# A change to a kernel

A Trainium2 kernel in Tile for eight cores. Each change is traced through the code before it is run; then its result is given, and at the end why.

## The inputs

From the reference program:

~~~python
kernel_name = 'mk_xattn_ffn_d1_seqx_r2_6088c4'
~~~

The reference program's inputs, by name, type and shape, before any split over the cores:

~~~text
x: bfloat16 [2, 2048, 512]
ctx_1024: bfloat16 [2, 128, 512]
mask_Bx1xSxS2_fk0: bfloat16 [2, 1, 2048, 128]
L0_xattn_wq_w: bfloat16 [512, 512]
L0_xattn_wq_b: bfloat16 [512]
L0_xattn_wk_w: bfloat16 [512, 512]
L0_xattn_wk_b: bfloat16 [512]
L0_xattn_wv_w: bfloat16 [512, 512]
L0_xattn_wv_b: bfloat16 [512]
L0_xattn_wo_w: bfloat16 [512, 512]
L0_xattn_wo_b: bfloat16 [512]
L0_ffn_w_freq_real: bfloat16 [512, 512]
L0_ffn_w_freq_imag: bfloat16 [512, 512]
L0_ffn_bias: bfloat16 [512]
~~~

## The kernel

This version passes the check below.

~~~python
import numpy as np
import concourse.bass as bass
import concourse.tile as tile
from concourse import mybir
from concourse.kernels.custom_comms.operand import get_peer_info
from concourse.libnrt import PhysicalAddress, logical_to_physical_core_id
from concourse.masks import make_identity
BF = mybir.dt.bfloat16
F32 = mybir.dt.float32
ACT = mybir.ActivationFunctionType
ALU = mybir.AluOpType
ENG = mybir.EngineType
D = 512
H = 16
HD = 32
ROWS = 512
KEYS = 128
N_CORES = 8
TINY = 1e-33
SAFE = 60.0
WARM = 8
LOADS = (
    "x0", "cs", "x1", "x23", "wq", "bqk", "wk", "wr", "ms", "wv", "bo", "wi", "ft", "bf", "wo", "gt",
)
EPS = 1e-5
def input_shard_spec():
    rows = ("core_b", "hbm")
    return {
        "x": ("core_a", rows, None),
        "ctx_1024": ("core_a", None, None),
        "mask_Bx1xSxS2_fk0": ("core_a", None, rows, None),
    }
def _bf16(a):
    import jax.numpy as jnp
    return np.asarray(jnp.asarray(a.astype(np.float32)).astype(jnp.bfloat16))
def _tables():
    k = np.arange(D)
    ang = 2.0 * np.pi * ((k[:, None] * k[None, :]) % D) / D
    C, S = np.cos(ang), np.sin(ang)
    f = np.zeros((4, 128, 2, 2, 192))
    g = np.zeros((2, 128, 4, 512))
    for nb in range(4):
        for par in range(2):
            n = slice(nb * 128 + par, nb * 128 + 128, 2)
            t = np.concatenate([S[:256, n], C[:256, n], -S[:256, n]], axis=1)
            f[nb, :, :, par] = t.reshape(2, 128, 192).transpose(1, 0, 2)
    for jh in range(2):
        j = slice(jh * 256, jh * 256 + 256)
        t = np.concatenate([C[:, j], -S[:, j]], axis=1) / D
        g[jh] = t.reshape(4, 128, 512).transpose(1, 0, 2)
    return _bf16(f), _bf16(g)
ORDER = [
    "st0:DVE", "st1:DVE", "rs0", "xh0:DVE", "xt0", "st2:DVE", "st3:DVE", "pb", "ct", "pbe:DVE",
    "rs1", "xe0:ACT", "q0", "rs2", "xh2:DVE", "q0e:DVE", "xh1:Pool", "xt2", "cte:ACT", "rs3",
    "xe2:DVE", "xh3:Pool", "xt1", "xe1:ACT", "fr0:Pool", "qq0:DVE", "k", "q1", "ke:DVE", "fr1:DVE",
    "s0", "mt", "kq:ACT", "q1e:DVE", "mte:DVE", "kn", "knm", "qq1:Pool", "s1", "e0", "nz0",
    "pa0:Pool", "e1", "xt3", "xe3:ACT", "v", "nz1", "ve:ACT", "pc0:DVE", "s2", "e2", "pb0:DVE",
    "fi1:Pool", "fi0:DVE", "q3", "q3e:ACT", "nz2", "s3", "q2", "e3", "pb1:DVE", "pc1:Pool",
    "pa1:DVE", "nz3", "q2e:ACT", "pc2:Pool", "pc3:Pool", "pv0", "qq3:ACT", "pa2:Pool", "u00", "u01",
    "pb2:DVE", "s4", "rc0", "xb1:Pool", "pv1", "qq2:ACT", "pb3:DVE", "nt0", "s5", "rc1", "pa3:DVE",
    "u10", "u11", "e4", "pv3", "e5", "nt1", "nz4", "ue0:ACT", "xb0:Pool", "pv2", "ue1:ACT", "s6",
    "a0", "nz5", "ae0:ACT", "pc5:Pool", "xb2:Pool", "rc3", "qn", "mb:DVE", "pa4:DVE", "qnm", "e6",
    "m", "rc2", "me:ACT", "ga", "pb4:Pool", "b0", "bd", "nt2", "nt3", "pc4:DVE", "pb5:Pool", "a1",
    "ae1:ACT", "x10", "fl", "s7", "c0", "b1", "ce0:ACT", "fle", "mo0", "e7", "pv4", "nm0", "nz6",
    "ag", "pa5:Pool", "vl", "x11", "xf0:Pool", "rc4", "sq0", "pa6:Pool", "pc6:Pool", "pv5",
    "pb6:Pool", "c1", "nt4", "rc5", "nt5", "nz7", "ce1:ACT", "l20", "if", "a2", "pc7:Pool",
    "pa7:DVE", "d0", "r20", "y00", "pb7:DVE", "ae2:ACT", "b2", "y01", "z01", "mo1", "nm1", "sq1",
    "i01", "x12", "pv6", "rc6", "nt6", "pv7", "c2", "ce2:ACT", "l21", "z00", "rc7", "xf1:Pool",
    "xb3:Pool", "r21", "d1", "nt7", "y10", "a3", "ae3:ACT", "i00", "mo2", "y11", "xf2:DVE", "b3",
    "nm2", "x13", "z10", "d2", "sq2", "o01", "l22", "z11", "r22", "o00", "i10", "i11", "o10", "y20",
    "z20", "o11", "i20", "y21", "c3", "ce3:ACT", "z21", "i21", "mo3", "o20", "o21", "d3",
    "xf3:Pool", "nm3", "sq3", "l23", "r23", "y30", "z30", "i30", "y31", "z31", "i31", "o30", "o31",
]
class Plan:
    def __init__(self):
        self.t = {}
    def add(self, name, eng, dur, deps=(), emit=None, at=None, take=None, give=(), alt=None):
        assert name not in self.t, name
        self.t[name] = dict(
            name=name, eng=eng, dur=dur, deps=list(deps), emit=emit, at=at, take=take,
            give=list(give), alt=alt,
        )
    def order(self):
        assert {e.split(":")[0] for e in ORDER} == set(self.t)
        return ORDER
def kernel(tc, ins, outs):
    nc = tc.nc
    x = ins["x"][:, :, :][0].rearrange("(p t) d -> p t d", t=4)
    ctx = ins["ctx_1024"][:, :, :][0]
    mask = ins["mask_Bx1xSxS2_fk0"][:, :, :, :][0, 0].rearrange("(p t) k -> p t k", t=4)
    out = outs[0][:, :, :].rearrange("b s d -> (b s) d")
    ftab_np, gtab_np = _tables()
    ftab = nc.inline_tensor(ftab_np, name="ftab")
    gtab = nc.inline_tensor(gtab_np, name="gtab")
    def wview(name):
        return ins[name][:, :].rearrange("(kb p) d -> p kb d", p=128)
    with (
        tc.tile_pool(name="const", bufs=1) as cp,
        tc.tile_pool(name="work", bufs=2) as wp,
        tc.tile_pool(name="small", bufs=4) as sp,
        tc.tile_pool(name="redo", bufs=1) as rp,
        tc.tile_pool(name="psc", bufs=2, space=bass.MemoryType.PSUM) as psc,
        tc.tile_pool(name="pctx", bufs=2, space=bass.MemoryType.PSUM) as pctx,
        tc.tile_pool(name="pgen", bufs=2, space=bass.MemoryType.PSUM) as pgen,
        tc.manual_schedule(
            engines={ENG.PE, ENG.Activation, ENG.DVE, ENG.Pool, ENG.SP}
        ),
    ):
        xs = cp.tile([128, 4, D], BF, name="xs")
        cs = cp.tile([128, D], BF, name="cs")
        bqk = cp.tile([8, 128], BF, name="bqk")
        wk = cp.tile([128, 4, D], BF, name="wk")
        wq = cp.tile([128, 4, D], BF, name="wq")
        ms = cp.tile([128, 4, KEYS], BF, name="ms")
        wv = cp.tile([128, 4, D], BF, name="wv")
        bv = cp.tile([1, D], BF, name="bv")
        wr = cp.tile([128, 4, D], BF, name="wr")
        wi = cp.tile([128, 4, D], BF, name="wi")
        bo = cp.tile([128, D], BF, name="bo")
        bf = cp.tile([128, D], BF, name="bf")
        ft = cp.tile([128, 2, 2, 192], BF, name="ft")
        gt = cp.tile([128, 4, 512], BF, name="gt")
        wo = cp.tile([128, 4, D], BF, name="wo")
        nc.scalar.preload_act_table_set("natural_log_exp_and_others")
        def load_freq(t, name):
            w = wview(name)
            nc.gpsimd.memset(t[0:1, 0], 0.0)
            nc.sync.dma_start(t[1:128, 0], w[1:128, 0])
            nc.sync.dma_start(t[:, 1:4], w[:, 1:4])
        pid = []
        def load(name):
            if name in ("x0", "x1"):
                t = int(name[1])
                nc.sync.dma_start(xs[:, t], x[:, t])
            elif name == "wq":
                nc.sync.dma_start(wq[:], wview("L0_xattn_wq_w"))
            elif name == "cs":
                nc.sync.dma_start(cs[:], ctx[:, :])
            elif name == "x23":
                nc.sync.dma_start(xs[:, 2:4], x[:, 2:4])
            elif name == "bqk":
                nc.sync.dma_start(bqk[0:4, :], ins["L0_xattn_wq_b"][:].rearrange("(a b) -> a b", b=128))
                nc.sync.dma_start(bqk[4:8, :], ins["L0_xattn_wk_b"][:].rearrange("(a b) -> a b", b=128))
            elif name == "wk":
                nc.sync.dma_start(wk[:], wview("L0_xattn_wk_w"))
            elif name == "ms":
                nc.sync.dma_start(ms[:], mask)
            elif name == "wv":
                nc.sync.dma_start(bv[:], ins["L0_xattn_wv_b"][:].rearrange("(a b) -> a b", a=1))
                nc.sync.dma_start(wv[:], wview("L0_xattn_wv_w"))
            elif name == "wr":
                load_freq(wr, "L0_ffn_w_freq_real")
            elif name == "wi":
                load_freq(wi, "L0_ffn_w_freq_imag")
            elif name == "ft":
                pid.append(nc.sync.partition_id())
                tab = ftab[:, :, :, :, :][bass.ds(pid[0] // 2, 1)]
                nc.sync.dma_start(ft[:], tab.rearrange("a p k r n -> (a p) k r n"))
            elif name == "gt":
                tab = gtab[:, :, :, :][bass.ds(pid[0] % 2, 1)]
                nc.sync.dma_start(gt[:], tab.rearrange("a p k n -> (a p) k n"))
            elif name == "bo":
                nc.sync.dma_start(bo[:], ins["L0_xattn_wo_b"][:].partition_broadcast(128))
            elif name == "bf":
                nc.sync.dma_start(bf[:], ins["L0_ffn_bias"][:].partition_broadcast(128))
            elif name == "wo":
                nc.sync.dma_start(wo[:], wview("L0_xattn_wo_w"))
        for name in LOADS:
            load(name)
        tiny = cp.tile([128, 128], BF, name="tiny")
        nc.vector.memset(tiny[:], TINY)
        epst = cp.tile([128, 1], F32, name="epst")
        nc.vector.memset(epst[:], EPS)
        mean_w = cp.tile([128, 1], BF, name="mean_w")
        nc.vector.memset(mean_w[:], -1.0 / D)
        one = cp.tile([1, 128], BF, name="one")
        nc.vector.memset(one[:], 1.0)
        va = cp.tile([128, H, HD + 1], BF, name="va")
        nc.vector.memset(va[:], 1.0)
        heads = cp.tile([128, 4, 128], BF, name="heads")
        nc.gpsimd.memset(heads[:], 0.0)
        for blk in range(4):
            for g in range(4):
                nc.gpsimd.memset(heads[g * 32 : g * 32 + 32, blk, blk * 4 + g : 128 : 16], 1.0)
        ones = cp.tile([128, 128], BF, name="ones")
        nc.vector.memset(ones[:], 1.0)
        ident = cp.tile([128, 128], BF, name="ident")
        make_identity(nc, ident[:])
        def keep_warm(n):
            w = psc.tile([128, 512], F32, name="warm", tag="sps")
            for _ in range(n):
                nc.tensor.matmul(
                    w[:], tiny[:], va[:].rearrange("p h d -> p (h d)")[:, 0:512],
                    start=True, stop=True,
                )
        def transposes(src, pool=pgen, tag="gen"):
            pt = pool.tile([128, len(src), 128], BF, name="pt", tag=tag)
            for i, s in enumerate(src):
                nc.tensor.transpose(pt[:, i], s, ident[:])
            return pt
        def blocks(ap):
            return [ap[:, i * 128 : (i + 1) * 128] for i in range(4)]
        def phys(logical):
            return PhysicalAddress.from_phys(logical_to_physical_core_id(logical))
        def engines(src, dst):
            return bin(get_peer_info(src, dst).peer_dma_mask).count("1")
        def sb(name, shape, dtype=BF):
            return cp.tile(shape, dtype, name=name)
        bT = sb("bT", [128, 8], F32)
        cT = sb("cT", [128, 4, KEYS])
        xh = sb("xh", [128, 4, D])
        xT = sb("xT", [128, 4, ROWS])
        qT = sb("qT", [128, 4, ROWS])
        kT = sb("kT", [128, 4, KEYS])
        mT = sb("mT", [128, 4, 128])
        xb = sb("xb", [128, 4, D], F32)
        ctl = sb("ctl", [128, 4, D])
        x1 = sb("x1", [128, 4, D])
        x1b = sb("x1b", [128, 4, D], F32)
        ys = {(t, h): sb(f"ys{t}{h}", [128, 2, D // 2]) for t in range(4) for h in range(2)}
        sdr = sb("sdr", [128, 2, 2, D])
        sdi = sb("sdi", [128, 2, 2, D])
        uT = sb("uT", [128, 4, 256])
        msl = sb("msl", [128, 256])
        qq = sb("qq", [128, 4, ROWS])
        kk = sb("kk", [128, 4, KEYS])
        mb = sb("mb", [128, 4, KEYS])
        peak = sb("peak", [128, 4], F32)
        unsafe = sb("unsafe", [128, 128])
        flag = sb("flag", [1, 2], F32)
        flag_i = sb("flag_i", [1, 1], mybir.dt.int32)
        mall = sb("mall", [128, N_CORES, 256])
        rx = sb("rx", [128, 4, 2, N_CORES - 1, D // 2])
        P = Plan()
        ps, tl = {}, {}
        def small(name):
            tl[name] = sp.tile([128, 1], F32, name=name, tag=name.rstrip("0123456789"))
            return tl[name]
        def copy_out(dst, src):
            def emit(eng):
                if eng == "ACT":
                    nc.scalar.copy(dst(), src())
                else:
                    nc.vector.tensor_copy(dst(), src())
            return emit
        def evac(name, src, dst, dep=None, act=478, dve=331, view=lambda ap: ap, first="ACT"):
            d = {"ACT": act, "DVE": dve}
            P.add(
                name, first, d[first], [dep or src],
                copy_out(dst, lambda: view(ps[src][:])), give=[src], alt=d,
            )
        def transpose_piece(name, src, pool=pgen, tag="gen"):
            def emit():
                ps[name] = transposes(src(), pool, tag)
            return emit
        P.add("ct", "PE", 430, emit=transpose_piece("ct", lambda: blocks(cs)), at="cs", take="gen")
        evac("cte", "ct", lambda: cT[:])
        def emit():
            ps["pb"] = pctx.tile([128, 8], BF, name="pb", tag="cps")
            nc.tensor.transpose(ps["pb"][:], bqk[:], ident[0:8, 0:8])
        P.add("pb", "PE", 60, emit=emit, at="bqk", take="cps")
        evac("pbe", "pb", lambda: bT[:], act=58, dve=70)
        def emit():
            ps["k"] = pgen.tile([128, 4, KEYS], F32, name="kps", tag="gen")
            for d in range(4):
                for k in range(4):
                    nc.tensor.matmul(
                        ps["k"][:, d], wk[:, k, d * 128 : (d + 1) * 128], cT[:, k],
                        start=(k == 0), stop=(k == 3),
                    )
        P.add("k", "PE", 986, ["cte"], emit, at="wk", take="gen")
        def add_bias(dst, src, b0, n, width):
            nc.vector.tensor_tensor(
                dst, src, bT[:, b0 : b0 + n].unsqueeze(2).broadcast_to([128, n, width]), ALU.add
            )
        def bias_evac(name, src, dst, b0, n, width, first):
            def emit(eng):
                if eng == "DVE":
                    add_bias(dst, ps[src][:], b0, n, width)
                else:
                    for i in range(n):
                        nc.scalar.activation(
                            dst[:, i], ps[src][:, i], ACT.Identity, bias=bT[:, b0 + i : b0 + i + 1]
                        )
            d = {"DVE": 602, "ACT": n * (144 + int(width * 0.833))}
            P.add(name, first, d[first], [src, "pbe"], emit, give=[src], alt=d)
        bias_evac("ke", "k", kT[:], 4, 4, KEYS, "DVE")
        def emit():
            ps["v"] = pgen.tile([128, D], F32, name="vps", tag="gen")
            for k in range(4):
                nc.tensor.matmul(ps["v"][:], cT[:, k], wv[:, k], start=(k == 0), stop=False)
            nc.tensor.matmul(ps["v"][:], one[:], bv[:], start=False, stop=True)
        P.add("v", "PE", 1310, ["cte"], emit, at="wv", take="gen")
        evac(
            "ve", "v", lambda: va[:, :, 0:HD], dve=602,
            view=lambda ap: ap.rearrange("p (h d) -> p h d", h=H),
        )
        P.add(
            "mt", "PE", 264, emit=transpose_piece("mt", lambda: [ms[:, t] for t in range(4)], pctx, "cps"),
            at="ms", take="cps",
        )
        evac("mte", "mt", lambda: mT[:])
        for t in range(4):
            def emit(eng, t=t):
                mv = tl["mv", t] = sp.tile([128, 2], F32, name="mv", tag="mv")
                if eng == "DVE":
                    st = sp.tile([128, 6], F32, name="st", tag="st")
                    nc.vector.bn_stats(st[:], xs[:, t])
                    nc.vector.bn_aggr(mv[:], st[:])
                else:
                    junk = wp.tile([128, D], BF, name="junk")
                    nc.scalar.activation(
                        junk[:], xs[:, t], ACT.Identity, scale=1.0 / D, accum_out=mv[:, 0:1]
                    )
                    shift = sp.tile([128, 1], F32, name="shift", tag="shift")
                    nc.scalar.mul(shift[:], mv[:, 0:1], -(D**-0.5))
                    nc.scalar.activation(
                        junk[:], xs[:, t], ACT.Square, scale=D**-0.5, bias=shift[:],
                        accum_out=mv[:, 1:2],
                    )
            P.add(
                f"st{t}", "DVE", 810, emit=emit, at=("x0", "x1", "x23", "x23")[t],
                alt={"DVE": 810, "ACT": 1750},
            )
            def emit(t=t):
                nc.scalar.activation(small(f"lnx{t}")[:], tl["mv", t][:, 1:2], ACT.Ln, bias=epst[:])
                nc.scalar.activation(small(f"rsx{t}")[:], tl[f"lnx{t}"][:], ACT.Exp, scale=-0.5)
            P.add(f"rs{t}", "ACT", 430, [f"st{t}"], emit)
            def emit(eng, t=t):
                (nc.vector if eng == "DVE" else nc.gpsimd).tensor_scalar(
                    xh[:, t], xs[:, t], tl["mv", t][:, 0:1], tl[f"rsx{t}"][:], ALU.subtract, ALU.mult
                )
            P.add(f"xh{t}", "DVE", 323, [f"rs{t}"], emit, alt={"DVE": 323, "Pool": 2043})
            P.add(
                f"xt{t}", "PE", 264, [f"xh{t}"],
                transpose_piece(f"xt{t}", lambda t=t: blocks(xh[:, t]), pctx, "cps"), take="cps",
            )
            evac(f"xe{t}", f"xt{t}", lambda t=t: xT[:, :, t * 128 : (t + 1) * 128])
        def q_piece(name, r0, n, blks):
            def emit():
                ps[name] = pgen.tile([128, len(blks), n], F32, name="qps", tag="gen")
                for i, db in enumerate(blks):
                    for k in range(4):
                        nc.tensor.matmul(
                            ps[name][:, i], wq[:, k, db * 128 : (db + 1) * 128], xT[:, k, r0 : r0 + n],
                            start=(k == 0), stop=(k == 3),
                        )
            P.add(
                name, "PE", 1050, [f"xe{t}" for t in range(r0 // 128, (r0 + n) // 128)], emit,
                at="wq", take="gen",
            )
        q_piece("q0", 0, 128, range(4))
        bias_evac("q0e", "q0", qT[:, :, 0:128], 0, 4, 128, "DVE")
        q_piece("q1", 128, 128, range(4))
        bias_evac("q1e", "q1", qT[:, :, 128:256], 0, 4, 128, "DVE")
        q_piece("q2", 256, 256, range(0, 2))
        bias_evac("q2e", "q2", qT[:, 0:2, 256:512], 0, 2, 256, "ACT")
        q_piece("q3", 256, 256, range(2, 4))
        bias_evac("q3e", "q3", qT[:, 2:4, 256:512], 2, 2, 256, "ACT")
        for t in range(4):
            P.add(
                f"xb{t}", "Pool", 1105, [], at="bo",
                emit=lambda eng, t=t: (nc.vector if eng == "DVE" else nc.gpsimd).tensor_tensor(
                    xb[:, t], xs[:, t], bo[:], ALU.add
                ),
                alt={"Pool": 1105, "DVE": 602},
            )
        for nm, w, sd in (("r", wr, sdr), ("i", wi, sdi)):
            for par, op in enumerate((ALU.add, ALU.subtract)):
                P.add(
                    f"f{nm}{par}", "DVE", 602, [], at="w" + nm,
                    emit=lambda eng, w=w, sd=sd, par=par, op=op: (
                        nc.vector if eng == "DVE" else nc.gpsimd
                    ).tensor_tensor(sd[:, par], w[:, 0:2], w[:, 2:4], op),
                    alt={"DVE": 602, "Pool": 2170},
                )
        for op in range(2):
            for o in range(2):
                def emit(op=op, o=o):
                    if o == 0:
                        ps[f"u{op}0"] = pgen.tile([128, 2, 2, 64, 2], F32, name="ups", tag="gen")
                    c = op * 2 + o
                    ob = slice(c * 128, (c + 1) * 128)
                    for par in range(2):
                        dst = ps[f"u{op}0"][:, o, :, :, par]
                        for k in range(2):
                            nc.tensor.matmul(
                                dst, sdr[:, par, k, ob], ft[:, k, par, 64:192],
                                start=(k == 0), stop=False,
                            )
                        for k in range(2):
                            nc.tensor.matmul(
                                dst, sdi[:, par, k, ob], ft[:, k, par, 0:128],
                                start=False, stop=(k == 1),
                            )
                deps = ["fr0", "fr1", "fi0", "fi1"] if o == 0 else [f"u{op}0"]
                P.add(
                    f"u{op}{o}", "PE", 470, deps, emit, at="ft", take="gen" if o == 0 else None
                )
            evac(
                f"ue{op}", f"u{op}0", lambda op=op: uT[:, op * 2 : op * 2 + 2], dep=f"u{op}1", dve=602,
                view=lambda ap: ap.rearrange("p o c n r -> p o (c n r)"),
            )
        def emit():
            ps["m"] = pgen.tile([128, 256], F32, name="mps", tag="gen")
            for o in range(4):
                nc.tensor.matmul(ps["m"][:], uT[:, o, 0:128], gt[:, o, 0:256], start=(o == 0), stop=False)
                nc.tensor.matmul(ps["m"][:], uT[:, o, 128:256], gt[:, o, 256:512], start=False, stop=(o == 3))
        P.add("m", "PE", 1048, ["ue0", "ue1"], emit, at="gt", take="gen")
        evac("me", "m", lambda: msl[:], act=264, dve=335)
        cc_of = []
        def emit():
            cc = cc_of[0]
            for arm in tc.SwitchCoreId([ENG.Pool], n=128):
                rank = arm.logical % N_CORES
                base = arm.logical - rank
                nrecv = 0
                for off in range(1, N_CORES):
                    to = phys(base + (rank + off) % N_CORES)
                    peer = get_peer_info(arm.pa, to)
                    cc.remote_dma(
                        mall[:, rank], msl[:], remote_sem=cc.sems[0],
                        pid=peer.peer_pid, routing_id=peer.peer_routing_id,
                        dma_engine_mask=peer.peer_dma_mask, local_sem=cc.sems[1],
                    )
                    nrecv += engines(to, arm.pa)
                nc.gpsimd.tensor_copy(mall[:, rank], msl[:])
                cc.wait_inc(cc.sems[0], nrecv, acquire=[mall[:]])
        P.add("ga", "Pool", 1000, ["me"], emit)
        P.add("ag", "AG", 3500, ["ga"])
        def square(name, src, dst, dep, n):
            def emit(eng):
                if eng == "ACT":
                    nc.scalar.activation(dst(), src(), ACT.Square)
                else:
                    e = nc.vector if eng == "DVE" else nc.gpsimd
                    e.tensor_tensor(dst(), src(), src(), ALU.mult)
            P.add(name, "Pool", 1105, [dep], emit, alt={"Pool": 1105, "ACT": 569, "DVE": 335})
        square("kq", lambda: kT[:], lambda: kk[:], "ke", 512)
        square("qq0", lambda: qT[:, :, 0:128], lambda: qq[:, :, 0:128], "q0e", 512)
        square("qq1", lambda: qT[:, :, 128:256], lambda: qq[:, :, 128:256], "q1e", 512)
        square("qq2", lambda: qT[:, 0:2, 256:512], lambda: qq[:, 0:2, 256:512], "q2e", 512)
        square("qq3", lambda: qT[:, 2:4, 256:512], lambda: qq[:, 2:4, 256:512], "q3e", 512)
        def norms(name, src, n, deps, dur, col):
            def emit():
                ps[name] = pgen.tile([128, n], F32, name="nps", tag="gen")
                for k in range(4):
                    nc.tensor.matmul(
                        ps[name][:], heads[:, k], src[:, k],
                        start=(k == 0), stop=(k == 3),
                    )
            P.add(name, "PE", dur, deps, emit, take="gen")
            def emit():
                nc.vector.tensor_reduce(
                    peak[:, col : col + 1], ps[name][:], mybir.AxisListType.X, ALU.max
                )
            P.add(name + "m", "DVE", 70 + int(n * 1.04), [name], emit, give=[name])
        norms("kn", kk, KEYS, ["kq"], 230, 0)
        norms("qn", qq, ROWS, [f"qq{i}" for i in range(4)], 870, 1)
        def emit(eng):
            if eng == "DVE":
                nc.vector.scalar_tensor_tensor(
                    mb[:], ms[:], 0.0, ms[:], ALU.not_equal, ALU.not_equal
                )
            else:
                nc.gpsimd.tensor_scalar(mb[:], ms[:], 0.0, 1.0, ALU.is_equal, ALU.subtract)
                nc.gpsimd.tensor_tensor(mb[:], mb[:], ms[:], ALU.add)
                nc.gpsimd.tensor_tensor(mb[:], mb[:], mb[:], ALU.mult)
        P.add("mb", "DVE", 602, [], emit, at="ms", alt={"DVE": 602, "Pool": 3315})
        def emit():
            nc.vector.tensor_tensor(peak[:, 2:3], peak[:, 0:1], peak[:, 1:2], ALU.mult)
            nc.vector.tensor_scalar(
                unsafe[:], peak[:, 2:3].broadcast_to([128, 128]), float(SAFE * SAFE * HD), 0.0,
                ALU.is_le, ALU.is_equal,
            )
        P.add("bd", "DVE", 340, ["knm", "qnm"], emit)
        def emit():
            ps["fl"] = pctx.tile([128, 128], F32, name="fps", tag="cps")
            for t in range(4):
                nc.tensor.matmul(ps["fl"][:], ones[:], mb[:, t], start=(t == 0), stop=False)
            nc.tensor.matmul(ps["fl"][:], ones[:], unsafe[:], start=False, stop=True)
        P.add("fl", "PE", 300, ["bd", "mb"], emit, take="cps")
        def emit():
            nc.vector.tensor_reduce(flag[:, 0:1], ps["fl"][0:1], mybir.AxisListType.X, ALU.max)
            nc.vector.tensor_scalar(flag_i[:], flag[:, 0:1], 0.0, None, ALU.is_gt)
        P.add("fle", "DVE", 330, ["fl"], emit, give=["fl"])
        bad = []
        def redo():
            kd = rp.tile([128, 4, 4, KEYS], BF, name="kd")
            nc.vector.memset(kd[:], 0.0)
            for g in range(4):
                pr = slice(g * 32, g * 32 + 32)
                nc.vector.tensor_copy(kd[pr, :, g], kT[pr])
            vv = rp.tile([128, H, HD], BF, name="vv")
            nc.vector.tensor_copy(vv[:], va[:, :, 0:HD])
            identf = rp.tile([128, 128], F32, name="identf")
            nc.vector.tensor_copy(identf[:], ident[:])
            redo_ps = psc.tile([128, 8, 128], F32, name="redo_ps", tag="sps")
            s_ps = p_ps = redo_ps
            c_ps = redo_ps[:].rearrange("p (b g) r -> p b g r", b=2)
            for i in range(8):
                t, half = divmod(i, 2)
                for b in range(2):
                    blk = half * 2 + b
                    nc.tensor.matmul(
                        s_ps[:, b * 4 : b * 4 + 4], qT[:, blk, t * 128 : (t + 1) * 128], kd[:, blk],
                        start=True, stop=True,
                    )
                sm = rp.tile([128, 8, KEYS], F32, name="sm")
                nc.vector.scalar_tensor_tensor(
                    sm[:], s_ps[:], float(HD) ** -0.5,
                    ms[:, t].unsqueeze(1).broadcast_to([128, 8, KEYS]), ALU.mult, ALU.mult,
                )
                zs = rp.tile([128, 8, KEYS], F32, name="zs")
                nc.vector.tensor_scalar(zs[:], sm[:], 0.0, -1e9, ALU.is_equal, ALU.mult)
                nc.vector.tensor_tensor(sm[:], sm[:], zs[:], ALU.add)
                r = rp.tile([128, 3, 8], F32, name="r")
                nc.vector.tensor_reduce(r[:, 0], sm[:], mybir.AxisListType.X, ALU.max)
                nc.vector.tensor_tensor(
                    sm[:], sm[:], r[:, 0].unsqueeze(2).broadcast_to([128, 8, KEYS]), ALU.subtract
                )
                nc.scalar.activation(sm[:], sm[:], ACT.Exp)
                nc.vector.tensor_reduce(r[:, 1], sm[:], mybir.AxisListType.X, ALU.add)
                nc.vector.reciprocal(r[:, 2], r[:, 1])
                nc.vector.tensor_tensor(
                    sm[:], sm[:], r[:, 2].unsqueeze(2).broadcast_to([128, 8, KEYS]), ALU.mult
                )
                for j in range(8):
                    nc.tensor.transpose(p_ps[:, j], sm[:, j], identf[:])
                pt = rp.tile([128, 8, 128], BF, name="pt")
                nc.scalar.copy(pt[:], p_ps[:])
                for b in range(2):
                    h = (half * 2 + b) * 4
                    nc.tensor.matmul(
                        c_ps[:, b], vv[:, h : h + 4].rearrange("p h d -> p (h d)"),
                        pt[:, b * 4 : b * 4 + 4], start=True, stop=True,
                    )
                if half == 0:
                    ct = rp.tile([128, 4, 128], BF, name="ct")
                for g in range(4):
                    pr = slice(g * 32, g * 32 + 32)
                    nc.scalar.copy(ct[pr, half * 2 : half * 2 + 2], c_ps[pr, :, g])
                if half == 0:
                    continue
                bank = [redo_ps[:, a : a + 4].rearrange("p a b -> p (a b)") for a in (0, 4)]
                for k in range(4):
                    nc.tensor.matmul(bank[0], ct[:, k], wo[:, k], start=(k == 0), stop=(k == 3))
                z = sm[:, 0:4].rearrange("p a b -> p (a b)")
                zb = sm[:, 4:8].rearrange("p a b -> p (a b)")
                nc.vector.tensor_tensor(z, bank[0], xs[:, t], ALU.add)
                nc.vector.tensor_tensor(z, z, bo[:], ALU.add)
                nc.vector.tensor_tensor(zb, z, bf[:], ALU.add)
                st = rp.tile([128, 8], F32, name="st")
                nc.vector.bn_stats(st[:, 0:6], z)
                nc.vector.bn_aggr(st[:, 6:8], st[:, 0:6])
                nc.scalar.activation(st[:, 0:1], st[:, 7:8], ACT.Ln, bias=epst[:])
                nc.scalar.activation(st[:, 1:2], st[:, 0:1], ACT.Exp, scale=-0.5)
                for k in range(4):
                    nc.tensor.transpose(redo_ps[:, 4 + k], sm[:, k], identf[:])
                zt = rp.tile([128, 4, 128], BF, name="zt")
                nc.scalar.copy(zt[:], redo_ps[:, 4:8])
                for k in range(4):
                    nc.tensor.matmul(
                        bank[0], zt[:, k], mall[:, 2 * k : 2 * k + 2].rearrange("p a f -> p (a f)"),
                        start=(k == 0), stop=(k == 3),
                    )
                for h in range(2):
                    hc = slice(h * 256, h * 256 + 256)
                    nc.vector.scalar_tensor_tensor(
                        ys[t, h][:, 0], bank[0][:, hc], st[:, 1:2], zb[:, hc], ALU.mult, ALU.add
                    )
        def emit():
            bad.append(
                nc.values_load(
                    flag_i[0:1, 0:1], engines=[ENG.PE, ENG.Activation, ENG.DVE], min_val=0, max_val=1,
                    skip_runtime_bounds_check_because="the flag is the result of a comparison",
                )
            )
        P.add("vl", "IF", 150, ["fle"], emit)
        def emit():
            with tc.If(bad[0] != 0):
                redo()
        P.add(
            "if", "IF", 450, ["vl", "q0e", "q1e", "q2e", "q3e", "ke", "ve"], emit,
            take="sps", give=["if"],
        )
        for i in range(8):
            t, gp = divmod(i, 2)
            def emit(i=i, t=t, gp=gp):
                ps[f"s{i}"] = psc.tile([128, 2, 4, 128], F32, name="sps", tag="sps")
                for blk in range(4):
                    for g in range(2):
                        pr = slice((gp * 2 + g) * 32, (gp * 2 + g) * 32 + 32)
                        nc.tensor.matmul(
                            ps[f"s{i}"][:, g, blk], kT[pr, blk], qT[pr, blk, t * 128 : (t + 1) * 128],
                            start=True, stop=True,
                        )
            q = {0: ["q0e"], 1: ["q1e"], 2: ["q2e", "q3e"], 3: ["q2e", "q3e"]}[t]
            P.add(f"s{i}", "PE", 373, ["ke"] + q, emit, take="sps")
            def emit(i=i):
                tl[f"e{i}"] = wp.tile([128, 8, 128], BF, name="e", tag="e", bufs=8)
                nc.scalar.activation(
                    tl[f"e{i}"][:], ps[f"s{i}"][:].rearrange("p g b r -> p (g b) r"),
                    ACT.Exp, scale=float(HD) ** -0.5,
                )
            P.add(f"e{i}", "ACT", 904, [f"s{i}"], emit)
            def emit(i=i, t=t):
                tl[f"nz{i}"] = wp.tile([128, 8, 128], BF, name="nz", tag="nz", bufs=8)
                nc.vector.scalar_tensor_tensor(
                    tl[f"nz{i}"][:], ps[f"s{i}"][:].rearrange("p g b r -> p (g b) r"), 0.0,
                    mT[:, t].unsqueeze(1).broadcast_to([128, 8, 128]),
                    ALU.not_equal, ALU.mult,
                )
                tl[f"p{i}"] = tl[f"nz{i}"]
            P.add(f"nz{i}", "DVE", 1135, [f"e{i}", "mte"], emit, give=[f"s{i}"])
            for nm, a, b, first in (("pa", 0, 2, "DVE"), ("pb", 2, 4, "Pool"), ("pc", 4, 8, "Pool")):
                def emit(eng, i=i, a=a, b=b):
                    e = nc.vector if eng == "DVE" else nc.gpsimd
                    e.tensor_tensor(
                        tl[f"p{i}"][:, a:b], tl[f"e{i}"][:, a:b], tl[f"nz{i}"][:, a:b], ALU.mult
                    )
                d = {"DVE": 67 + (b - a) * 67, "Pool": 60 + (b - a) * 262}
                P.add(f"{nm}{i}", first, d[first], [f"nz{i}"], emit, alt=d)
            def emit(i=i, gp=gp):
                cps = ps[f"pv{i}"] = pctx.tile([128, 4, 2, HD + 1], F32, name="cps", tag="cps")
                vg = va[:].rearrange("p (b r) d -> p b r d", r=4)[:, :, gp * 2 : gp * 2 + 2]
                nc.tensor.matmul(cps[:], tiny[:], vg, start=True, stop=False, skip_group_check=True)
                for g in range(2):
                    for blk in range(4):
                        nc.tensor.matmul(
                            cps[:, blk, g], tl[f"p{i}"][:, g * 4 + blk], vg[:, blk, g],
                            start=False, stop=(g == 1 and blk == 3), skip_group_check=True,
                        )
            P.add(f"pv{i}", "PE", 436, [f"pa{i}", f"pb{i}", f"pc{i}", "ve"], emit, take="cps")
            def emit(i=i):
                tl[f"rc{i}"] = sp.tile([128, 4, 2], F32, name="rc", tag="rc")
                nc.vector.reciprocal(tl[f"rc{i}"][:], ps[f"pv{i}"][:, :, :, HD])
            P.add(f"rc{i}", "DVE", 115, [f"pv{i}"], emit)
            def emit(i=i, t=t, gp=gp):
                nc.vector.tensor_tensor(
                    ctl[:, t].rearrange("p (b r d) -> p b r d", b=4, r=4)[:, :, gp * 2 : gp * 2 + 2],
                    ps[f"pv{i}"][:, :, :, 0:HD],
                    tl[f"rc{i}"][:].unsqueeze(3).broadcast_to([128, 4, 2, HD]),
                    ALU.mult,
                )
            P.add(f"nt{i}", "DVE", 335, [f"rc{i}"], emit, give=[f"pv{i}"])
        order = []
        def send(t, h):
            cc = cc_of[0]
            order.append((t, h))
            got = cc.sems[2 + 2 * t + h]
            hc = slice(h * 256, h * 256 + 256)
            for arm in tc.SwitchCoreId([ENG.Pool, ENG.SP], n=128):
                rank = arm.logical % N_CORES
                base = arm.logical - rank
                root = phys(base)
                if rank:
                    peer = get_peer_info(arm.pa, root)
                    cc.remote_dma(
                        rx[:, t, h, rank - 1], ys[t, h][:, 0], remote_sem=got,
                        pid=peer.peer_pid, routing_id=peer.peer_routing_id,
                        dma_engine_mask=peer.peer_dma_mask, local_sem=cc.sems[1],
                    )
                else:
                    total = sum(engines(phys(base + r_), root) for r_ in range(1, N_CORES))
                    cc.wait_inc(got, total, acquire=[rx[:, t, h]])
                    ov = out.rearrange("(c p t) d -> t p c d", t=4, p=128)
                    nc.sync.dma_start(ov[t][:, 0, hc], ys[t, h][:, 0])
                    nc.sync.dma_start(ov[t][:, 1:8, hc], rx[:, t, h])
                if len(order) == 8:
                    n = sum(
                        engines(arm.pa, phys(base + (rank + off) % N_CORES)) for off in range(1, N_CORES)
                    )
                    if rank:
                        n += 8 * engines(arm.pa, root)
                    cc.wait_inc(
                        cc.sems[1], n, acquire_for_writing=[msl[:], *(ys[k][:] for k in order)],
                        block_collective=True,
                    )
        for t in range(4):
            P.add(
                f"a{t}", "PE", 264, [f"nt{2 * t}", f"nt{2 * t + 1}"],
                transpose_piece(f"a{t}", lambda t=t: blocks(ctl[:, t])), take="gen",
            )
            tl[f"ae{t}"] = cp.tile([128, 4, 128], BF, name=f"cTt{t}")
            evac(f"ae{t}", f"a{t}", lambda t=t: tl[f"ae{t}"][:])
            def emit(t=t):
                ps[f"b{t}"] = pgen.tile([128, D], F32, name="ops", tag="gen")
                for k in range(4):
                    nc.tensor.matmul(
                        ps[f"b{t}"][:], tl[f"ae{t}"][:, k], wo[:, k], start=(k == 0), stop=(k == 3)
                    )
            P.add(f"b{t}", "PE", 1052, [f"ae{t}"], emit, at="wo", take="gen")
            P.add(
                f"x1{t}", "DVE", 602, [f"b{t}", f"xb{t}"],
                lambda t=t: nc.vector.tensor_tensor(x1[:, t], ps[f"b{t}"][:], xb[:, t], ALU.add),
                give=[f"b{t}"],
            )
            P.add(
                f"xf{t}", "Pool", 1105, [f"x1{t}"],
                lambda eng, t=t: (nc.vector if eng == "DVE" else nc.gpsimd).tensor_tensor(
                    x1b[:, t], x1[:, t], bf[:], ALU.add
                ),
                at="bf", alt={"Pool": 1105, "DVE": 602},
            )
            P.add(
                f"c{t}", "PE", 264, [f"x1{t}"],
                transpose_piece(f"c{t}", lambda t=t: blocks(x1[:, t])), take="gen",
            )
            tl[f"ce{t}"] = cp.tile([128, 4, 128], BF, name=f"x1T{t}")
            evac(f"ce{t}", f"c{t}", lambda t=t: tl[f"ce{t}"][:])
            def emit(t=t):
                ps[f"mo{t}"] = pctx.tile([128, 1], F32, name="nmean_ps", tag="cps")
                for k in range(4):
                    nc.tensor.matmul(
                        ps[f"mo{t}"][:], tl[f"ce{t}"][:, k], mean_w[:], start=(k == 0), stop=(k == 3)
                    )
            P.add(f"mo{t}", "PE", 76, [f"ce{t}"], emit, take="cps")
            P.add(
                f"nm{t}", "ACT", 52, [f"mo{t}"],
                lambda t=t: nc.scalar.copy(small(f"nmean{t}")[:], ps[f"mo{t}"][:]), give=[f"mo{t}"],
            )
            def emit(t=t):
                junk = wp.tile([128, D], BF, name="junk")
                nc.scalar.activation(
                    junk[:], x1[:, t], ACT.Square, bias=tl[f"nmean{t}"][:],
                    accum_out=small(f"ssd{t}")[:],
                )
            P.add(f"sq{t}", "ACT", 740, [f"nm{t}"], emit)
            P.add(
                f"l2{t}", "ACT", 188, [f"sq{t}"],
                lambda t=t: nc.scalar.activation(
                    small(f"lny{t}")[:], tl[f"ssd{t}"][:], ACT.Ln, bias=epst[:], scale=1.0 / D
                ),
            )
            P.add(
                f"r2{t}", "ACT", 95, [f"l2{t}"],
                lambda t=t: nc.scalar.activation(
                    small(f"rsy{t}")[:], tl[f"lny{t}"][:], ACT.Exp, scale=-0.5
                ),
            )
            def emit(t=t):
                ps[f"d{t}"] = pgen.tile([128, D], F32, name="yps", tag="gen")
                for k in range(4):
                    nc.tensor.matmul(
                        ps[f"d{t}"][:], tl[f"ce{t}"][:, k],
                        mall[:, 2 * k : 2 * k + 2].rearrange("p a f -> p (a f)"),
                        start=(k == 0), stop=(k == 3),
                    )
            P.add(f"d{t}", "PE", 1052, [f"ce{t}", "ag"], emit, take="gen")
            for h in range(2):
                hc = slice(h * 256, h * 256 + 256)
                P.add(
                    f"y{t}{h}", "DVE", 397, [f"d{t}", f"r2{t}", f"xf{t}", "if"] + [f"y{t}0"] * h,
                    lambda t=t, h=h, hc=hc: nc.vector.scalar_tensor_tensor(
                        ys[t, h][:, bass.ds(bad[0], 1)].rearrange("p a f -> p (a f)"), ps[f"d{t}"][:, hc], tl[f"rsy{t}"][:], x1b[:, t, hc],
                        ALU.mult, ALU.add,
                    ),
                    give=[f"d{t}"] * h,
                )
                P.add(f"z{t}{h}", "Pool", 250, [f"y{t}{h}"], lambda t=t, h=h: send(t, h))
                P.add(f"i{t}{h}", "IN", 1210, [f"z{t}{h}"])
                P.add(f"o{t}{h}", "OUT", 1480, [f"i{t}{h}"])
        keep_warm(WARM)
        with tc.collective(
            replica_groups=[list(range(N_CORES))], shared_outs=[mall[:], rx[:]], sems=10
        ) as cc:
            cc_of.append(cc)
            for entry in P.order():
                name, _, eng = entry.partition(":")
                piece = P.t[name]
                if piece["alt"]:
                    piece["emit"](eng or piece["eng"])
                elif piece["emit"]:
                    piece["emit"]()
~~~

## The check

Each version is built for the chip and then run in the instruction-level simulator with its race detector on. The run must end, and the outputs must be finite and agree with the reference within bounds. A version can fail by a data race, a semaphore race, a deadlock, NaN or inf, wrong values, a read of memory that it has not written, or a refusal by the build. The simulator fills memory that was never written with NaN and refuses most reads of bytes that still belong to an earlier tile. Tile gives a tile its slot at its first write; tiles of one tag take their slots in the order in which the code first writes them, while other ready work may be reordered; a deadlock over slots is found when the kernel is built.

## Change 1, to the kernel above

~~~diff
--- before.py
+++ after.py
@@ -19,8 +19,9 @@
 TINY = 1e-33
 SAFE = 60.0
 WARM = 8
+NEAR_FAR = (1, 2, 8)
 LOADS = (
-    "x0", "cs", "x1", "x23", "wq", "bqk", "wk", "wr", "ms", "wv", "bo", "wi", "ft", "bf", "wo", "gt",
+    "x0", "x23", "x1", "cs", "wq", "bqk", "wk", "ms", "wr", "ft", "wv", "wi", "gt", "bo", "bf", "wo",
 )
 EPS = 1e-5
 def input_shard_spec():
@@ -50,26 +51,27 @@
         g[jh] = t.reshape(4, 128, 512).transpose(1, 0, 2)
     return _bf16(f), _bf16(g)
 ORDER = [
-    "st0:DVE", "st1:DVE", "rs0", "xh0:DVE", "xt0", "st2:DVE", "st3:DVE", "pb", "ct", "pbe:DVE",
-    "rs1", "xe0:ACT", "q0", "rs2", "xh2:DVE", "q0e:DVE", "xh1:Pool", "xt2", "cte:ACT", "rs3",
-    "xe2:DVE", "xh3:Pool", "xt1", "xe1:ACT", "fr0:Pool", "qq0:DVE", "k", "q1", "ke:DVE", "fr1:DVE",
-    "s0", "mt", "kq:ACT", "q1e:DVE", "mte:DVE", "kn", "knm", "qq1:Pool", "s1", "e0", "nz0",
-    "pa0:Pool", "e1", "xt3", "xe3:ACT", "v", "nz1", "ve:ACT", "pc0:DVE", "s2", "e2", "pb0:DVE",
-    "fi1:Pool", "fi0:DVE", "q3", "q3e:ACT", "nz2", "s3", "q2", "e3", "pb1:DVE", "pc1:Pool",
-    "pa1:DVE", "nz3", "q2e:ACT", "pc2:Pool", "pc3:Pool", "pv0", "qq3:ACT", "pa2:Pool", "u00", "u01",
-    "pb2:DVE", "s4", "rc0", "xb1:Pool", "pv1", "qq2:ACT", "pb3:DVE", "nt0", "s5", "rc1", "pa3:DVE",
-    "u10", "u11", "e4", "pv3", "e5", "nt1", "nz4", "ue0:ACT", "xb0:Pool", "pv2", "ue1:ACT", "s6",
-    "a0", "nz5", "ae0:ACT", "pc5:Pool", "xb2:Pool", "rc3", "qn", "mb:DVE", "pa4:DVE", "qnm", "e6",
-    "m", "rc2", "me:ACT", "ga", "pb4:Pool", "b0", "bd", "nt2", "nt3", "pc4:DVE", "pb5:Pool", "a1",
-    "ae1:ACT", "x10", "fl", "s7", "c0", "b1", "ce0:ACT", "fle", "mo0", "e7", "pv4", "nm0", "nz6",
-    "ag", "pa5:Pool", "vl", "x11", "xf0:Pool", "rc4", "sq0", "pa6:Pool", "pc6:Pool", "pv5",
-    "pb6:Pool", "c1", "nt4", "rc5", "nt5", "nz7", "ce1:ACT", "l20", "if", "a2", "pc7:Pool",
-    "pa7:DVE", "d0", "r20", "y00", "pb7:DVE", "ae2:ACT", "b2", "y01", "z01", "mo1", "nm1", "sq1",
-    "i01", "x12", "pv6", "rc6", "nt6", "pv7", "c2", "ce2:ACT", "l21", "z00", "rc7", "xf1:Pool",
-    "xb3:Pool", "r21", "d1", "nt7", "y10", "a3", "ae3:ACT", "i00", "mo2", "y11", "xf2:DVE", "b3",
-    "nm2", "x13", "z10", "d2", "sq2", "o01", "l22", "z11", "r22", "o00", "i10", "i11", "o10", "y20",
-    "z20", "o11", "i20", "y21", "c3", "ce3:ACT", "z21", "i21", "mo3", "o20", "o21", "d3",
-    "xf3:Pool", "nm3", "sq3", "l23", "r23", "y30", "z30", "i30", "y31", "z31", "i31", "o30", "o31",
+    "st0:DVE", "st3:DVE", "rs0", "xh0:DVE", "rs3", "xt0", "ct", "xh3:Pool", "xe0:ACT", "st1:DVE",
+    "rs1", "pb", "st2:DVE", "pbe:ACT", "rs2", "fr0:Pool", "q0", "xh1:DVE", "xt1", "fr1:Pool", "xt3",
+    "cte:DVE", "q0e:DVE", "k", "xe1:ACT", "qq0:ACT", "mb:DVE", "xe3:ACT", "ke:DVE", "kq:ACT", "q1",
+    "xh2:DVE", "s0", "e0", "q1e:DVE", "xt2", "mt", "kn", "xe2:DVE", "mte:DVE", "s1", "e1", "knm",
+    "nz0", "qq1:ACT", "q3", "v", "pb0:Pool", "q3e:ACT", "s3", "q2", "nz1", "s2", "pa0:Pool",
+    "ve:ACT", "fi0:DVE", "e3", "q2e:ACT", "fi1:DVE", "pb1:Pool", "u00", "pc0:DVE", "xb1:Pool",
+    "pv0", "e2", "pa1:DVE", "nz3", "pb3:Pool", "u01", "pc1:DVE", "rc0", "u10", "xb2:Pool", "pv1",
+    "nz2", "rc1", "s4", "u11", "s5", "nt0", "qq3:ACT", "ue0:ACT", "qq2:ACT", "e4", "nt1", "qn",
+    "pc2:DVE", "ue1:ACT", "pb2:Pool", "pa3:Pool", "pa2:DVE", "e5", "nz4", "pv2", "pc3:Pool", "qnm",
+    "a0", "ae0:ACT", "s6", "pv3", "m", "nz5", "me:ACT", "pc4:Pool", "rc3", "pa5:DVE", "b0", "e6",
+    "rc2", "nt3", "nt2", "xb0:Pool", "bd", "pb4:Pool", "a1", "ga", "pa4:DVE", "ag", "fl", "s7",
+    "ae1:ACT", "x10", "pb5:Pool", "c0", "ce0:ACT", "b1", "fle", "nz6", "mo0", "pv4", "e7", "nm0",
+    "pc5:Pool", "xf0:Pool", "vl", "x11", "pv5", "rc4", "nt4", "pc6:Pool", "sq0", "c1", "rc5", "nt5",
+    "nz7", "ce1:ACT", "if", "a2", "pa6:Pool", "pb7:DVE", "pb6:Pool", "l20", "d0", "ae2:ACT", "b2",
+    "r20", "pc7:Pool", "mo1", "y00", "nm1", "z00", "n00", "pa7:DVE", "sq1", "pv6", "y01", "x12",
+    "pv7", "l21", "o00n", "z01", "rc7", "c2", "n01", "o01n", "rc6", "r21", "nt7", "i01", "i00",
+    "ce2:ACT", "o01f", "o00f", "d1", "xf1:Pool", "nt6", "a3", "ae3:ACT", "xf2:Pool", "y10", "mo2",
+    "y11", "nm2", "z10", "b3", "xb3:Pool", "sq2", "l22", "d2", "r22", "x13", "i10", "c3", "z11",
+    "i11", "ce3:ACT", "mo3", "y20", "o10", "o11", "y21", "z20", "z21", "i20", "i21", "o20",
+    "xf3:Pool", "o21", "nm3", "d3", "sq3", "l23", "r23", "y30", "z30", "y31", "z31", "n31", "i30",
+    "o30", "o31n", "i31", "o31f",
 ]
 class Plan:
     def __init__(self):
@@ -644,12 +646,19 @@
                     ALU.mult,
                 )
             P.add(f"nt{i}", "DVE", 335, [f"rc{i}"], emit, give=[f"pv{i}"])
-        order = []
+        order, later = [], []
         def send(t, h):
             cc = cc_of[0]
             order.append((t, h))
-            got = cc.sems[2 + 2 * t + h]
-            hc = slice(h * 256, h * 256 + 256)
+            sent = len(order)
+            got = cc.sems[1 + sent]
+            split = sent in NEAR_FAR
+            far_got = cc.sems[10 + NEAR_FAR.index(sent)] if split else got
+            if split:
+                later.append((t, h, 4, 8, far_got))
+            far = later[:] if sent != 1 else []
+            if far:
+                later.clear()
             for arm in tc.SwitchCoreId([ENG.Pool, ENG.SP], n=128):
                 rank = arm.logical % N_CORES
                 base = arm.logical - rank
@@ -657,16 +666,25 @@
                 if rank:
                     peer = get_peer_info(arm.pa, root)
                     cc.remote_dma(
-                        rx[:, t, h, rank - 1], ys[t, h][:, 0], remote_sem=got,
+                        rx[:, t, h, rank - 1], ys[t, h][:, 0],
+                        remote_sem=got if rank < 4 else far_got,
                         pid=peer.peer_pid, routing_id=peer.peer_routing_id,
                         dma_engine_mask=peer.peer_dma_mask, local_sem=cc.sems[1],
                     )
                 else:
-                    total = sum(engines(phys(base + r_), root) for r_ in range(1, N_CORES))
-                    cc.wait_inc(got, total, acquire=[rx[:, t, h]])
                     ov = out.rearrange("(c p t) d -> t p c d", t=4, p=128)
-                    nc.sync.dma_start(ov[t][:, 0, hc], ys[t, h][:, 0])
-                    nc.sync.dma_start(ov[t][:, 1:8, hc], rx[:, t, h])
+                    def store(t, h, a, b, sem):
+                        cc.wait_inc(
+                            sem, sum(engines(phys(base + r_), root) for r_ in range(a, b)),
+                            acquire=[rx[:, t, h, a - 1 : b - 1]],
+                        )
+                        nc.sync.dma_start(
+                            ov[t][:, a:b, h * 256 : h * 256 + 256], rx[:, t, h, a - 1 : b - 1]
+                        )
+                    nc.sync.dma_start(ov[t][:, 0, h * 256 : h * 256 + 256], ys[t, h][:, 0])
+                    store(t, h, 1, 4 if split else 8, got)
+                    for late in far:
+                        store(*late)
                 if len(order) == 8:
                     n = sum(
                         engines(arm.pa, phys(base + (rank + off) % N_CORES)) for off in range(1, N_CORES)
@@ -760,10 +778,18 @@
                 )
                 P.add(f"z{t}{h}", "Pool", 250, [f"y{t}{h}"], lambda t=t, h=h: send(t, h))
                 P.add(f"i{t}{h}", "IN", 1210, [f"z{t}{h}"])
-                P.add(f"o{t}{h}", "OUT", 1480, [f"i{t}{h}"])
+                if (t, h) in ((0, 0), (0, 1), (3, 1)):
+                    P.add(f"n{t}{h}", "NIN", 290, [f"z{t}{h}"])
+                    P.add(f"o{t}{h}n", "OUT", 740, [f"n{t}{h}"])
+                    P.add(
+                        f"o{t}{h}f", "OUT", 740,
+                        [f"i{t}{h}"] + ([f"o{t}{h}n"] if t else ["o01n"] * h + ["o00n"]),
+                    )
+                else:
+                    P.add(f"o{t}{h}", "OUT", 1480, [f"i{t}{h}"])
         keep_warm(WARM)
         with tc.collective(
-            replica_groups=[list(range(N_CORES))], shared_outs=[mall[:], rx[:]], sems=10
+            replica_groups=[list(range(N_CORES))], shared_outs=[mall[:], rx[:]], sems=13
         ) as cc:
             cc_of.append(cc)
             for entry in P.order():
~~~

### Trace

1. The hunks in order.
 - Constants: `NEAR_FAR = (1, 2, 8)` is added, and `LOADS` is permuted.
 - `ORDER`: the whole emission order and the engine suffixes change. This touches tags `sps`, `cps`, `gen`, `rc`, `e`, `nz`, and splits three `o` entries into `n`, `o..n`, `o..f`.
 - `send` head: sems become `1 + sent`, and `10 + index` for a far half; a list `later` is added.
 - `send` body: `remote_sem` is chosen by rank; the root stores through `store(t, h, a, b, sem)` on slices of `rx` and `out`.
 - Plan: `n00`, `n01`, `n31`, `o..n`, `o..f` replace `o00`, `o01`, `o31`.
 - Collective: `sems=10` becomes 13.

2. `LOADS`: all 16 names remain, each once. Does any load use a value made later? `gt` reads `pid[0]`, appended by `ft`; the new order has `"ms", "wr", "ft", "wv", "wi", "gt"`, so `ft` comes first. The other loads are DMAs into their own tiles, ordered against readers by tracked accesses. The `memset` of `t[0:1, 0]` and the DMA of `t[1:128, 0]` name disjoint partitions. Closed.

3. Does `assert {e.split(":")[0] for e in ORDER} == set(self.t)` hold? New pieces: n00, n01, n31, o00n, o00f, o01n, o01f, o31n, o31f; all nine are in the list. `o00`, `o01`, `o31` are in neither set. The remaining o10, o11, o20, o21, o30 are listed. The st, rs, xh, xt, xe, s, e, nz, pa, pb, pc, pv, rc, nt families are complete. Pieces without `emit` trace nothing, so the new ones cost no instruction.

4. Is every producer emitted before its reader? Checks at moved places:
 - q0 follows xe0; q0e follows pbe (now ACT); k follows cte.
 - q3 and q2 follow xe3 and xe2; s3 and s2 follow q1e; nz0 follows e0 and mte.
 - pv0 follows pb0, pa0, ve, pc0. pv1 follows pb1, pa1, pc1. pv3 follows pb3, pa3, pc3.
 - u00 follows fr0, fr1, fi0, fi1. qn follows qq0, qq1, qq3, qq2.
 - d0 follows ga, ce0. y00 follows if, r20, xf0, d0.
 - a3 follows nt7 then nt6. y20 follows xf2 and r22. x13 follows b3 and xb3.
 No reader precedes its writer, and no `ps`/`tl` key is missing.

5. `gen`, two slots, order of first writes: ct, q0, k, q1, kn, q3, v, q2, u00, u10, qn, a0, m, b0, a1, c0, b1, c1, a2, d0, b2, c2, d1, a3, b3, d2, c3, d3. From the third on, each needs one of the two slots to be free.
 - First trips: k needs cte, q1 needs q0e, kn needs ke; all earlier.
 - Middle: qn needs ue0, a0 needs ue1, m needs qnm, c0 needs x10, a2 needs x11, d0 needs ce1; all earlier.
 - Last: c2 needs y01, d1 needs x12, b3 needs ae3, which frees a3's slot, c3 needs x13, d3 needs ce3, which frees c3's slot; all earlier.
 Since each release comes earlier in one global order, the in-order engine streams form no cycle.

6. `cps`, two slots: xt0, pb, xt1, xt3, xt2, mt, pv0, pv1, pv2, pv3, fl, mo0, pv4, pv5, mo1, pv6, pv7, mo2, mo3. xt1 needs xe0, xt3 needs pbe, xt2 needs xe1, mt needs xe3, pv0 needs xe2, pv1 needs mte. pv2 needs nt0, pv3 needs nt1, fl and mo0 need nt3 and nt2, pv4 needs fle, pv5 needs nm0, mo1 needs nt4, pv6 needs nt5, pv7 needs nm1. Is mo2 troubled by nt7 preceding nt6? It wants a slot freed by nt7 or nt6, and `"nt6", "a3", "ae3:ACT", "xf2:Pool", "y10", "mo2"` places even the later of the two before it. mo3 can take the other. Closed.

7. `sps`: warm, s0, s1, s3, s2, s4, s5, s6, s7, redo. s3 takes s0's slot after nz0; s2 takes s1's after nz1; s4 needs nz3, s5 needs nz2, s6 needs nz4, s7 needs nz5, redo needs nz6. All are earlier, so swapping pairs 2 and 3 is consistent. `rc` has four slots: rc4 follows nt0, rc5 nt1, rc7 nt3, rc6 nt2. `e` and `nz` have eight slots for eight tiles.

8. Engines: does a new suffix put Pool on PSUM? Pool pieces are xh3, fr0, fr1, pa/pb/pc, xb, xf, all SBUF operands. PSUM readers run on ACT or DVE (`cte:DVE`, `pbe:ACT`, `xe2:DVE`). qq0 to qq3 on ACT use `ACT.Square`, already used by sq, so no new function arises.

9. `send` by hand. The z order is z00, z01, z10, z11, z20, z21, z30, z31, so `sent` runs 1 to 8 with z31 eighth.
 - sent 1: `got` = sems[2], `far_got` = sems[10]; later = [(0,0,4,8,s10)], far = [].
 - sent 2: got = sems[3], far_got = sems[11]; far holds both halves and `later` is cleared.
 - sent 5: got = sems[6]; no split; far is empty.
 - sent 8: got = sems[9], far_got = sems[12]; far = [(3,1,4,8,s12)].
 The highest index is 12 with `sems=13`. Sems 0 and 1 keep their meaning. No deferred store is left over, and `far` is fixed before the arm loop, so all arms agree.

10. Can a wait be met by another increment? Ranks 1 to 3 raise `got`; ranks 4 to 7 raise `far_got`. At the root of a split, `store(t, h, 1, 4, got)` waits for the sum over r_ = 1..3, exactly those who raise it; the far store sums r_ = 4..7. An unsplit send has `far_got = got`, and `store(t, h, 1, 8, got)` sums 1..7. Each of these sems serves one send, or one half of one send, and is waited for in full. The Trainium skill's DMA page says only the full count shows that data landed, and that transfers sharing a semaphore can fill one another's count; here the awaited count includes every transfer on that semaphore.

11. Indices: rank r writes `rx[:, t, h, rank - 1]`. The near store reads `rx[..., 0:3]` into c 1:4; the far store reads 3:7 into c 4:8; together with c 0 from `ys` they cover 0..7. Both sides have shapes [128, 3, 256], [128, 4, 256] or [128, 7, 256]. `acquire` names the very slice the DMA reads. Does the deferred (0,0) store use the wrong t or h? `store` takes its own `t, h`, and `late` carries them. `hc` has no remaining use in `send`.

12. Can the root's later wait block peers? In z01 it waits for far halves of sends 1 and 2. Peers issue those after y00 and y01, which depend on their own mall from ga, finished by the root earlier. Peers wait only on their own local sem at sent 8: `n` still counts 7 gather and 8 output transfers through sems[1], eight sends each. No cycle between cores. The root's ys store now precedes the wait but still reads bytes written by y.

13. The `if` piece: `vl` follows fle, and redo reads mall, kT, qT, va, all emitted before it; y pieces follow it. xf and xb do not feed redo. Closed.

14. The riskiest new access is the deferred read of `rx[:, 0, 0, 3:7]` in z01's block. It closes by `acquire=[rx[:, t, h, a - 1 : b - 1]]` with the far semaphore's full sum. Slots, names and counts all agree. How the builder lowers two or three `wait_inc` calls in one arm is not printed, and some risk remains there. The forecast is a pass.

Verdict before the run: it passes the check (chance of passing: 88 in 100).

### Result

The version passed the check.

## Why change 1 passed

A near version deadlocked:

~~~text
concourse.bass_interp.DeadlockException: Deadlock detected!
 Core 0 deadlocked waiting for Sem96 (barrier_Pool_Activation_PE_DVE_SP_gather), sem=3 is_ge 4 in instruction I-10863
 Core 0 deadlocked waiting for Sem97 (barrier_Pool_Activation_PE_DVE_SP_release), sem=0 is_ge 1 in instruction I-10857
~~~

From that version to this one:

~~~diff
--- before.py
+++ after.py
@@ -653,6 +653,11 @@
             sent = len(order)
             got = cc.sems[1 + sent]
-            far_got = cc.sems[10 + NEAR_FAR.index(sent)] if sent in NEAR_FAR else got
-            hc = slice(h * 256, h * 256 + 256)
+            split = sent in NEAR_FAR
+            far_got = cc.sems[10 + NEAR_FAR.index(sent)] if split else got
+            if split:
+                later.append((t, h, 4, 8, far_got))
+            far = later[:] if sent != 1 else []
+            if far:
+                later.clear()
             for arm in tc.SwitchCoreId([ENG.Pool, ENG.SP], n=128):
                 rank = arm.logical % N_CORES
@@ -669,19 +674,16 @@
                 else:
                     ov = out.rearrange("(c p t) d -> t p c d", t=4, p=128)
-                    def store(a, b, sem=got, t=t, h=h, hc=hc):
+                    def store(t, h, a, b, sem):
                         cc.wait_inc(
                             sem, sum(engines(phys(base + r_), root) for r_ in range(a, b)),
                             acquire=[rx[:, t, h, a - 1 : b - 1]],
                         )
-                        nc.sync.dma_start(ov[t][:, a:b, hc], rx[:, t, h, a - 1 : b - 1])
-                    nc.sync.dma_start(ov[t][:, 0, hc], ys[t, h][:, 0])
-                    if sent in NEAR_FAR:
-                        store(1, 4)
-                        later.append(lambda f=store, sem=far_got: f(4, 8, sem))
-                        if sent != 1:
-                            while later:
-                                later.pop(0)()
-                    else:
-                        store(1, 8)
+                        nc.sync.dma_start(
+                            ov[t][:, a:b, h * 256 : h * 256 + 256], rx[:, t, h, a - 1 : b - 1]
+                        )
+                    nc.sync.dma_start(ov[t][:, 0, h * 256 : h * 256 + 256], ys[t, h][:, 0])
+                    store(t, h, 1, 4 if split else 8, got)
+                    for late in far:
+                        store(*late)
                 if len(order) == 8:
                     n = sum(
~~~

The easiest place to break is the deferred far store, because `send` traces one arm for each of 128 logical cores while `later` is a Python list shared by all arms. The passing code appends once per split send, before the loop (`later.append((t, h, 4, 8, far_got))`), and freezes `far = later[:] if sent != 1 else []`. Every root arm then emits the same stores, each with its own arm's `base` and `root`.

The near version appended inside the root arm. With `n=128` and eight ranks there are 16 root arms, so send 1 left 16 closures. In send 2 the arm of logical core 0 added one, and `while later:` emptied all 17 there. Core 0 thus announced the (0,0) far count 16 times, although ranks 4 to 7 send it once. The other root arms found only their own entry, and lost their (0,0) far store.

A count declared without `block_collective=True` holds no engine, but its dependents and the kernel's end wait for it. Core 0 therefore waits for increments that never come. The message shows core 0 with `sem=3 is_ge 4` at the gather barrier, so one arrival is missing. It does not name the semaphore; by the code the only count that core 0 announces more than once is the far one of send 1, on `cc.sems[10]`. The rule on announced counts is how `cc.wait_inc` works; the arm counting comes from the code.

The trace in hindsight. Step 9 decided it: "`far` is fixed before the arm loop, so all arms agree" is the very line that separates this version from the deadlocked one, though the shared list's danger was not spelled out. Step 10 supplies the matching counts.

Step 12 is false in "Peers wait only on their own local sem at sent 8": every arm in `ga` also has `cc.wait_inc(cc.sems[0], nrecv, acquire=[mall[:]])`. The other counts hold: 28 `gen` tiles, 19 `cps` tiles, nine new pieces, highest semaphore index 12.

The pass settles step 14's doubt about several `wait_inc` calls in one arm, which rested on unprinted builder lowering. It does not settle a run on the chip, which was not run.

To carry over. When work is deferred from one `send` to a later one through a Python list, check that the list is filled and emptied outside the `SwitchCoreId` arm loop, so each root arm announces each of its semaphore counts exactly once.
